# A change to a kernel

A Trainium2 kernel in raw Bass. Each change is traced through the code before it is run; then its result is given, and at the end why.

## The inputs

From the reference program:

~~~python
kernel_name = 'mk_decoder_postln_d1_seqx_r8_68d850'
~~~

The reference program's inputs, by name, type and shape:

~~~text
x: float32 [64, 64, 128]
ctx_768: float32 [64, 64, 96]
L0_attn_g1: float32 [128]
L0_attn_Wq: float32 [1024, 128]
L0_attn_Wkv: float32 [128, 128]
L0_attn_Wout: float32 [128, 1024]
L0_attn_g2: float32 [128]
L0_xattn_Wq: float32 [128, 1024]
L0_xattn_Wk: float32 [96, 1024]
L0_xattn_Wv: float32 [96, 1024]
L0_xattn_Wo: float32 [1024, 128]
L0_xattn_bo: float32 [128]
L0_ffn_Wr: float32 [8, 128]
L0_ffn_br: float32 [8]
L0_ffn_Wl1: float32 [8, 128, 512]
L0_ffn_bl1: float32 [8, 512]
L0_ffn_Wl2: float32 [8, 256, 128]
L0_ffn_bl2: float32 [8, 128]
L0_ffn_biases_N: float32 [8]
~~~

## The kernel

This version passes the check below. Parts that the changes do not touch are left out, as marked.

~~~python
from contextlib import ExitStack
import concourse.bass as bass
# ... lines 3 to 8 stand in the diff
P = 128
D = 128
SEQ = 64
PB = P // SEQ
HEADS = 16
DH = 64
# ... lines 15 to 21 stand in the diff
    TOK = x.shape[0]
    T = TOK // P
    CD = ctxT.shape[0]
    NE = wrT.shape[1]
    HID = wl2.shape[2] * P
    NH = HID // P
    GT = 4
    G = T // GT
    GN = GT * P
    W = NBLK * P
    HW = W // 2
    ctx = ExitStack()
    with ctx:
        def sb(name, shape, dt=F32):
            return ctx.enter_context(nc.sbuf_tensor(name, shape, dt))
        def sem(name):
# ... lines 38 to 44 stand in the diff
        euler = sb("euler", [P, 32])
        caps = sb("caps", [P, HEADS + 1])
        g1_sb = sb("g1_sb", [P, 1])
        g2_sb = sb("g2_sb", [P, D])
        bo_sb = sb("bo_sb", [P, D])
# ... lines 50 to 53 left out
        wkv_sb = sb("wkv_sb", [P, 2 * DH])
        wout_sb = sb("wout_sb", [P, NBLK, D])
# ... lines 56 to 58 left out
        xwo_sb = sb("xwo_sb", [P, NBLK, D])
        wr_sb = sb("wr_sb", [P, NE])
        wl1_hi, wl1_lo = sb("wl1_hi", [P, NE, 2 * HID], F32R), sb("wl1_lo", [P, NE, 2 * HID], F32R)
        wl2_sb = sb("wl2_sb", [P, NE, NH, D])
        bl1_sb = sb("bl1_sb", [P, NE, 2 * NH])
        bl2_sb = sb("bl2_sb", [NE, D])
        X = sb("X", [P, T, D])
        st = sb("st", [P, 6])
        mv = sb("mv", [P, 2, 2])
        ve = sb("ve", [P, 2, 1])
        rs = sb("rs", [P, 2, 1])
# ... lines 70 to 75 stand in the diff
        wide = sb("wide", [P, W + DH])
        ssq = sb("ssq", [P, HEADS + 1])
        rq = sb("rq", [P, HEADS + 1])
        rinv = sb("rinv", [P, HEADS + 1])
        qn = sb("qn", [P, W])
        kn = sb("kn", [P, PB, DH])
        QT = sb("QT", [P, 2, NBLK, P])
        KBD = sb("KBD", [P, 2, PB, NBLK, P])
        VBD = sb("VBD", [P, 2, PB, NBLK, P])
# ... lines 85 to 88 left out
        rL = sb("rL", [P, 2, HEADS])
        mx = sb("mx", [P, HEADS])
        st2 = sb("st2", [P, 6])
        mv2 = sb("mv2", [P, 2])
        ve2 = sb("ve2", [P, 1])
        rs2 = sb("rs2", [P, 1])
        r1 = sb("r1", [P, D])
        r2 = sb("r2", [P, D])
# ... lines 97 to 132 left out
        staged, split, consts = sem("staged"), sem("split"), sem("consts")
# ... lines 134 to 139 left out
                           xwv_lo[:, c * HW:(c + 1) * HW]))
        for n in range(NE):
            slices.append((wl1[:, n, :], P, wl1_hi[:, n, :], wl1_lo[:, n, :]))
# ... lines 143 to 152 stand in the diff
            "sh", "ex", "exs", "es", "er", "ew", "ewT_ps", "ewT", "bias", "init", "w1", "silu", "g", "w2", "acc",
            "st", "mv", "ve", "rstd", "yo", "out")}
        def pipeline(eng, body, first, last):
            for i in range(first):
                body(i, i % 2)
            with eng.Fori(first // 2, T // 2 - 1) as j:
                body(2 * j, 0)
                body(2 * j + 1, 1)
            for i in range(T - 2, last + 1):
                body(i, i % 2)
        A_FIRST, B_FIRST = 6, 4
        def ffn_loop(eng, group):
            group(0, 0)
            group(1, 1)
            with eng.Fori(1, G // 2 - 1) as j:
# ... lines 168 to 173 left out
            nc.vector.tensor_copy(seen[:, 1:2], seen[:, 0:1])
        def pool_copy(dst, src):
            one = ones[:, :]
# ... lines 177 to 182 stand in the diff
                return
            fn(t, (p - back) % 2)
        @block.sync
        def _(sp):
            x_v = x.rearrange("(t p) d -> p t d", p=P)
            sp.dma_start(X[:, 0:4, :], x_v[:, 0:4, :]).then_inc(x_first, 16)
# ... lines 189 to 191 left out
            for n, (src, rows, _, _) in enumerate(slices):
# ... lines 193 to 195 left out
                if n == 0:
                    sp.dma_start(wout_sb[:, :, :], woutT).then_inc(w_self, 16)
                    sp.dma_start(g2_sb[:, :], g2.partition_broadcast(P)).then_inc(w_self, 16)
                if n == 1:
                    sp.dma_start(X[:, 4:T, :], x_v[:, 4:T, :]).then_inc(x_rest, 16)
        @block.gpsimd
# ... lines 202 to 208 stand in the diff
            nc.gpsimd.memset(caps[:, HEADS:HEADS + 1], 1.0e12).then_inc(consts, 1)
            pool.wait_ge(consts, 6)
            nc.gpsimd.affine_select(out=ident[:, :], in_=ident[:, :], compare_op=ALU.is_equal, fill=0.0, base=0,
                                    pattern=[[-1, P]], channel_multiplier=1).then_inc(consts, 1)
            pool.wait_ge(consts, 7)
            nc.gpsimd.iota(iota8[:, :], pattern=[[1, NE]], base=0, channel_multiplier=0,
# ... lines 215 to 223 stand in the diff
            nc.gpsimd.dma_start(bo_sb[:, :], bo.partition_broadcast(P)).then_inc(w_cross, 16)
            nc.gpsimd.dma_start(wr_sb[:, :], wrT).then_inc(w_ffn, 16)
            nc.gpsimd.dma_start(br_sb[:, :], br.partition_broadcast(P)).then_inc(w_ffn, 16)
            nc.gpsimd.dma_start(bN_sb[:, :], bN.partition_broadcast(P)).then_inc(w_ffn, 16)
# ... lines 228 to 234 stand in the diff
            def norms(t, p):
                pool.wait_ge(a["ssq"], t + 1)
# ... lines 237 to 259 stand in the diff
                if later(t, 2):
                    pool.wait_ge(b["xT_ps"], t - 1)
                pool_copy(xs[:, p, :], X[:, bass.ds(t, 1), :].rearrange("q a d -> q (a d)"))\
                  .then_inc(b["xs"], 1)
            def cross_tail(t, p):
                pool.wait_ge(b["z3"], t + 1)
                nc.gpsimd.tensor_tensor(rs3[:, :], ve3[:, :], mhalf[:, 0:1], ALU.pow).then_inc(b["zrstd"], 1)
            def cross(i, p):
                if isinstance(i, int) and i == 0:
# ... lines 269 to 272 left out
            def group_front(g, p):
                pool.wait_ge(b["x2"], GT * (g + 1))
                if later(g, 1):
                    pool.wait_ge(f["xT_ps"], g)
                pool_copy(xg[:, :, :], X[:, bass.ds(g * GT, GT), :]).then_inc(f["xs"], 1)
# ... lines 278 to 292 left out
        def _(act):
            def x_T(t, p):
# ... lines 295 to 313 left out
            def q_T(t, p):
# ... lines 315 to 322 left out
                for c in range(2):
                    act.wait_ge(a["qT_ps"], 2 * t + c + 1)
                    nc.scalar.activation(QT[:, p, c * HBLK:(c + 1) * HBLK, :].rearrange("d a q -> d (a q)"),
                                         bank[4 + c][:, :], ACT.Copy).then_inc(a["qT"], 1)
            def exp_half(t, p, c):
                if later(t, 2):
                    act.wait_ge(a["pT_ps"], 2 * (t - 1))
                act.wait_ge(a["s"], 2 * t + c + 1)
                nc.scalar.activation(PR[:, p, c * HW:(c + 1) * HW], bank[6][:, :], ACT.Exp, scale=16.0)\
                  .then_inc(a["exp"], 1)
            def p_T(t, p, c):
                if later(t, 1):
                    act.wait_ge(a["o"], 2 * t)
                v = PT[:, :].rearrange("k (s a q) -> k s a q", s=PB, a=NBLK)
                act.wait_ge(a["pT_ps"], 2 * t + c + 1)
                nc.scalar.activation(v[:, :, c * HBLK:(c + 1) * HBLK, :],
                                     bank[4 + c][:, :].rearrange("k (a s q) -> k s a q", a=HBLK, s=PB),
                                     ACT.Copy).then_inc(a["pT"], 1)
            def o_T(t, p, s):
# ... lines 342 to 344 left out
                nc.scalar.activation(OT[:, :, s * SEQ:(s + 1) * SEQ],
                                     bank[7][:, :].rearrange("d (a q) -> d a q", a=NBLK), ACT.Copy)\
                  .then_inc(a["oT"], 1)
            def y_evac(t, p):
                act.wait_ge(a["y"], t + 1)
                if later(t, 1):
                    act.wait_ge(a["yn"], t)
                nc.scalar.activation(yS[:, :], bank[0][:, 0:D], ACT.Copy).then_inc(a["yS"], 1)
            act.wait_ge(w_self, 64)
            act.wait_ge(zeroed, 1)
# ... lines 355 to 369 stand in the diff
            act.wait_ge(a["x1"], T)
            act.wait_ge(b["zero"], 1)
            def bx_T(t, p):
                act.wait_ge(b["xT_ps"], t + 1)
                if later(t, 2):
                    act.wait_ge(b["q"], 2 * (t - 1))
                nc.scalar.activation(xT[:, p, :], bank[0][:, 0:P], ACT.Copy).then_inc(b["xT"], 1)
            def c_hi(t, p):
                act.wait_ge(b["ctx"], 16 * (t + 1))
                if later(t, 2):
                    act.wait_ge(b["v"], 2 * (t - 1))
                nc.scalar.activation(cT_hi[:, p, :], cT[:, p, :], ACT.Copy).then_inc(b["chi"], 1)
            def load_ctx(t, p):
                if later(t, 1):
                    act.wait_ge(b["ctx"], 16 * t)
                if later(t, 2):
                    act.wait_ge(b["k"], 2 * (t - 1))
# ... lines 387 to 399 stand in the diff
                    r = slice(h * DH, (h + 1) * DH)
                    k = nc.scalar.activation(KBD[r, p, :, c * HBLK:(c + 1) * HBLK, r],
                                             bank[2 + c][r, :].rearrange("d (a s k) -> d s a k", a=HBLK, s=PB),
                                             ACT.Copy)
                k.then_inc(b["kbd"], 1)
            def b_exp(t, p, c):
                act.wait_ge(b["sub"], 2 * t + c + 1)
                v = PR[:, p, c * HW:(c + 1) * HW]
                nc.scalar.activation(v, v, ACT.Exp, scale=DH ** -0.5).then_inc(b["exp"], 1)
            def b_oT(t, p):
                if later(t, 1):
                    act.wait_ge(b["y"], t)
                for c in range(2):
                    act.wait_ge(b["oT_ps"], 2 * t + c + 1)
                    nc.scalar.activation(OT[:, c * HBLK:(c + 1) * HBLK, :].rearrange("d a q -> d (a q)"),
                                         bank[4 + c][:, :], ACT.Copy).then_inc(b["oT"], 1)
            def b_pT(t, p):
                if later(t, 1):
                    act.wait_ge(b["pv"], 2 * t)
                for c in range(2):
                    act.wait_ge(b["pT_ps"], 2 * t + c + 1)
                    nc.scalar.activation(PT[:, c * HW:(c + 1) * HW], bank[4 + c][:, :], ACT.Copy)\
                      .then_inc(b["pT"], 1)
            def cross(i, p):
                if isinstance(i, int) and i == 0:
# ... lines 425 to 440 stand in the diff
                act.wait_ge(f["xT_ps"], g + 1)
                if later(g, 2):
                    act.wait_ge(f["sc_ps"], g - 1)
                    act.wait_ge(f["xlo"], g - 1)
                nc.scalar.activation(fT[:, p, :], bank[6][:, :], ACT.Copy).then_inc(f["xT"], 1)
                act.wait_ge(f["xT"], g + 1)
                if later(g, 2):
                    act.wait_ge(f["w1"], 2 * NH * NE * (g - 1))
                nc.scalar.activation(fT_hi[:, p, :], fT[:, p, :], ACT.Copy).then_inc(f["xhi"], 1)
            def front_ew(g, p):
# ... lines 451 to 453 left out
                nc.scalar.activation(ewT[:, :], bank[6][0:NE, :], ACT.Copy).then_inc(f["ewT"], 1)
            out_v = out.rearrange("(t p) d -> p t d", p=P)
            def store(g, p):
# ... lines 457 to 459 left out
                act.dma_start(out_v[:, bass.ds(g * GT, GT), :], yo[:, p, :, :]).then_inc(f["out"], 16)
# ... lines 461 to 467 left out
                      .then_inc(f["silu"], 1)
            def group(g, p):
# ... lines 470 to 476 stand in the diff
                    if n == 4 and later(g, 1):
                        store(g - 1, 1 - p)
# ... lines 479 to 484 left out
        def _(dve):
# ... lines 486 to 488 left out
            V.memset(VBD[:, :, :, 0, :], 0.0).then_inc(zeroed, 1)
            def split_slice(n):
# ... lines 491 to 494 left out
                V.tensor_tensor(lo, stage[0:rows, :], hi.bitcast(F32), ALU.subtract).then_inc(split, 1)
            def ln_a(t, p):
                V.bn_stats(st[:, :], X[:, bass.ds(t, 1), :].rearrange("q a d -> q (a d)")).then_inc(a["stats"], 1)
# ... lines 498 to 500 left out
                V.tensor_scalar(ve[:, p, :], mv[:, p, 1:2], EPS, None, ALU.add).then_inc(a["var"], 1)
            def ln_b(t, p):
                dve.wait_ge(a["rstd"], t + 1)
                if later(t, 2):
                    dve.wait_ge(a["xT_ps"], t - 1)
                V.tensor_scalar(xn[:, p, :], X[:, bass.ds(t, 1), :].rearrange("q a d -> q (a d)"), mv[:, p, 0:1],
                                rs[:, p, :], ALU.subtract, ALU.mult).then_inc(a["xn"], 1)
# ... lines 508 to 511 left out
            def sums(t, p):
# ... lines 513 to 517 left out
            def normalise(t, p):
                dve.wait_ge(a["pow"], t + 1)
                if later(t, 1):
                    dve.wait_ge(a["kn"], t)
                V.tensor_tensor(rinv[:, :], rq[:, :], caps[:, :], ALU.min).then_inc(a["cap"], 1)
                dve.wait_ge(a["cap"], t + 1)
                dve.wait_ge(a["vS"], t + 1)
                if later(t, 1):
                    dve.wait_ge(a["knT"], t)
                V.tensor_scalar(kn[:, :, :], bank[1][:, 0:DH].unsqueeze(1).broadcast_to([P, PB, DH]),
                                rinv[:, HEADS:HEADS + 1], None, ALU.mult).then_inc(a["kn"], 1)
                for c in range(2):
                    if later(t, 1):
                        dve.wait_ge(a["qT_ps"], 2 * t)
                    hs = slice(c * HEADS // 2, (c + 1) * HEADS // 2)
                    V.tensor_tensor(qn[:, c * HW:(c + 1) * HW].rearrange("q (h d) -> q h d", d=DH),
                                    bank[2 + c][:, :].rearrange("q (h d) -> q h d", d=DH),
                                    rinv[:, hs].unsqueeze(2).broadcast_to([P, HEADS // 2, DH]), ALU.mult)\
                     .then_inc(a["qn"], 1)
            def v_bd(t, p):
# ... lines 538 to 540 left out
                for s in range(PB):
                    for h in range(2):
                        v = V.tensor_copy(VBD[h * DH:(h + 1) * DH, p, s, 0, h * DH:(h + 1) * DH],
# ... lines 544 to 557 stand in the diff
                dve_wait(a["y1"], t + 1)
# ... lines 559 to 573 stand in the diff
                V.bn_aggr(mv3[:, :], st3[:, :]).then_inc(a["z2"], 1)
                dve.wait_ge(a["z2"], t + 1)
                V.tensor_scalar(ve3[:, :], mv3[:, 1:2], EPS, None, ALU.add).then_inc(a["z3"], 1)
            def tail_c(t, p):
                dve.wait_ge(a["zrstd"], t + 1)
                V.tensor_scalar(X[:, bass.ds(t, 1), :].rearrange("q a d -> q (a d)"), r1[:, :], mv3[:, 0:1],
                                rs3[:, :], ALU.subtract, ALU.mult).then_inc(a["x1"], 1)
# ... lines 581 to 587 stand in the diff
                    ln_a(0, 0)
                    ln_b(0, 0)
                    x_lo(0, 0)
# ... lines 591 to 605 stand in the diff
            pipeline(dve, body, A_FIRST, T + 3)
            V.memset(KBD[:, :, :, 1:NBLK, :], 0.0)
            V.memset(VBD[:, :, :, 1:NBLK, :], 0.0).then_inc(b["zero"], 1)
            def c_lo(t, p):
                dve.wait_ge(b["chi"], t + 1)
                if later(t, 2):
                    dve.wait_ge(b["v"], 2 * (t - 1))
                V.tensor_tensor(cT_lo[:, p, :], cT[:, p, :], cT_hi[:, p, :].bitcast(F32), ALU.subtract)\
                 .then_inc(b["clo"], 1)
            def b_max(t, p, c):
                dve.wait_ge(b["s"], 2 * t + c + 1)
                v = bank[6][:, :].rearrange("q (h k) -> q h k", k=SEQ)
                V.tensor_reduce(mx[:, 0:HEADS // 2], v, AX.X, ALU.max).then_inc(b["max"], 1)
                dve.wait_ge(b["max"], 2 * t + c + 1)
                if later(t, 2):
                    dve.wait_ge(b["pT_ps"], 2 * (t - 1))
# ... lines 622 to 638 stand in the diff
                 .then_inc(b["sum"], 1)
                dve.wait_ge(b["sum"], t + 1)
                V.reciprocal(rL[:, p, :], L[:, :]).then_inc(b["rl"], 1)
            def b_on(t, p, c):
                dve.wait_ge(b["pv"], 2 * t + c + 1)
                dve.wait_ge(b["rl"], t + 1)
                if later(t, 1):
                    dve.wait_ge(b["oT_ps"], 2 * t)
                hs = slice(c * HEADS // 2, (c + 1) * HEADS // 2)
                V.tensor_tensor(wide[:, c * HW:(c + 1) * HW].rearrange("q (h d) -> q h d", d=DH),
# ... lines 649 to 651 left out
            def b_tail_a(t, p):
                dve.wait_ge(b["y"], t + 1)
                V.tensor_tensor(r1[:, :], bank[1][:, 0:D], X[:, bass.ds(t, 1), :].rearrange("q a d -> q (a d)"),
                                ALU.add).then_inc(b["r"], 1)
                dve.wait_ge(b["r"], t + 1)
                V.tensor_tensor(r2[:, :], r1[:, :], bo_sb[:, :], ALU.add).then_inc(b["rb"], 1)
                dve.wait_ge(b["rb"], t + 1)
                V.bn_stats(st3[:, :], r2[:, :]).then_inc(b["z1"], 1)
                dve_wait(b["z1"], t + 1)
                V.bn_aggr(mv3[:, :], st3[:, :]).then_inc(b["z2"], 1)
                dve.wait_ge(b["z2"], t + 1)
                V.tensor_scalar(ve3[:, :], mv3[:, 1:2], EPS, None, ALU.add).then_inc(b["z3"], 1)
            def b_tail_b(t, p):
                dve.wait_ge(b["zrstd"], t + 1)
                V.tensor_scalar(X[:, bass.ds(t, 1), :].rearrange("q a d -> q (a d)"), r2[:, :], mv3[:, 0:1],
                                rs3[:, :], ALU.subtract, ALU.mult).then_inc(b["x2"], 1)
            dve.wait_ge(w_cross, 64)
            def cross(i, p):
                if isinstance(i, int) and i == 0:
# ... lines 671 to 682 stand in the diff
            dve.wait_ge(w_ffn, 96)
            def front(g, p):
                dve.wait_ge(f["xhi"], g + 1)
                if later(g, 2):
                    dve.wait_ge(f["w1"], 2 * NH * NE * (g - 1))
                V.tensor_tensor(fT_lo[:, p, :], fT[:, p, :], fT_hi[:, p, :].bitcast(F32), ALU.subtract)\
                 .then_inc(f["xlo"], 1)
            def router(g, p):
                shape = [P, GT, NE]
                dve.wait_ge(f["sc_ps"], g + 1)
                V.tensor_tensor(sc[:, :, :], bank[7][:, 0:GT * NE].rearrange("p (a b) -> p a b", a=GT),
                                br_sb[:, :].unsqueeze(1).broadcast_to(shape), ALU.add).then_inc(f["sc"], 1)
# ... lines 695 to 697 left out
                V.tensor_reduce(smax[:, :], sc[:, :, :], AX.X, ALU.max).then_inc(f["smax"], 1)
# ... lines 699 to 711 left out
                io = iota8[:, :].unsqueeze(1).broadcast_to(shape)
                V.tensor_tensor(sel[:, :, :], io, topf[:, :, 0:1].broadcast_to(shape), ALU.is_equal)
                V.tensor_tensor(sel1[:, :, :], io, topf[:, :, 1:2].broadcast_to(shape), ALU.is_equal)\
# ... lines 715 to 720 stand in the diff
                dve.wait_ge(f["exs"], g + 1)
                V.tensor_reduce(es[:, :], exs[:, :, :], AX.X, ALU.add).then_inc(f["es"], 1)
# ... lines 723 to 725 left out
                V.tensor_tensor(ew[:, p, :, :], exs[:, :, :], er[:, :].unsqueeze(2).broadcast_to(shape), ALU.mult)\
                 .then_inc(f["ew"], 1)
            def gates(g, n):
                q = n % 2
                for c in range(NH):
# ... lines 731 to 735 left out
                    V.scalar_tensor_tensor(out=gT[:, q, c, :], in0=bank[2 * c + 1][:, :],
                                           scalar=bl1_sb[:, n, NH + c:NH + c + 1], in1=sg[:, c, :],
                                           op0=ALU.add, op1=ALU.mult).then_inc(f["g"], 1)
# ... lines 739 to 753 left out
            def out_a(g):
# ... lines 755 to 763 left out
                V.tensor_scalar(fve[:, :], fmv[:, :, 1], EPS, None, ALU.add).then_inc(f["ve"], 1)
# ... lines 765 to 772 left out
            def group(g, p):
                more = not (isinstance(g, int) and g == G - 1)
                for n in range(NE):
# ... lines 776 to 782 left out
                    else:
                        if n == 1 and later(g, 1):
                            out_b(g - 1, 1 - p)
# ... lines 786 to 797 stand in the diff
            out_b(G - 1, 1)
        @block.tensor
        def _(pe):
            M = nc.tensor.matmul
            def three(out_, l_hi, l_lo, r_hi, r_lo):
                M(out_, l_hi, r_lo, start=True, stop=False)
                M(out_, l_lo, r_hi, start=False, stop=False)
# ... lines 805 to 812 stand in the diff
                if later(t, 1):
                    pe.wait_ge(a["kn"], t)
                M(bank[1][:, 0:2 * DH], xT[:, p, :], wkv_sb[:, :], start=True, stop=True).then_inc(a["kv"], 1)
                pe.wait_ge(a["xlo"], t + 1)
                if later(t, 1):
                    pe.wait_ge(a["qn"], 2 * t)
                for c in range(2):
                    s = slice(c * HW, (c + 1) * HW)
                    three(bank[2 + c][:, :], xT_hi[:, p, :], xT_lo[:, p, :], wq_hi[:, s], wq_lo[:, s])\
# ... lines 822 to 831 stand in the diff
                    pe.wait_ge(a["qn"], 2 * t + c + 1)
                    if later(t, 2):
                        pe.wait_ge(a["pT"], 2 * (t - 2) + c + 1)
                    for k in range(HBLK):
                        blk = c * HBLK + k
                        m = nc.tensor.transpose(bank[4 + c][:, k * P:(k + 1) * P], qn[:, blk * P:(blk + 1) * P],
                                                ident[:, :])
                    m.then_inc(a["qT_ps"], 1)
            def scores(t, p, c):
                pe.wait_ge(a["kbd"], t + 1)
# ... lines 842 to 852 stand in the diff
                if isinstance(t, int) and t + 1 >= T:
                    pe.wait_ge(a["qT"], 2 * T)
                else:
                    pe.wait_ge(a["qT"], 2 * (t + 1) + c + 1)
                for k in range(HBLK):
                    blk = c * HBLK + k
                    m = nc.tensor.transpose(bank[4 + c][:, k * P:(k + 1) * P], PR[:, p, blk * P:(blk + 1) * P],
                                            ident[:, :])
                m.then_inc(a["pT_ps"], 1)
            def values(t, p, s):
                pe.wait_ge(a["pT"], 2 * (t + 1))
                pe.wait_ge(a["v"], t + 1)
                if later(t, 1) or s:
                    pe.wait_ge(a["oT"], 2 * t + s)
                M(bank[7][:, :], VBD[:, p, s, 0, :], PT[:, s * HW:(s + 1) * HW], start=True, stop=True)\
# ... lines 868 to 897 stand in the diff
            pe.wait_ge(w_cross, 64)
            pe.wait_ge(split, 2 * CROSS_SPLITS)
            pe.wait_ge(b["zero"], 1)
            def bx_T(t, p):
                pe.wait_ge(b["xs"], t + 1)
                if later(t, 1):
                    pe.wait_ge(b["xT"], t)
                nc.tensor.transpose(bank[0][:, 0:P], xs[:, p, :], ident[:, :]).then_inc(b["xT_ps"], 1)
# ... lines 906 to 912 stand in the diff
                          start=True, stop=True)
                m.then_inc(b["q"], 1)
            def b_k(t, p, c):
                pe.wait_ge(b["ctx"], 16 * (t + 1))
                pe.wait_ge(b["qT"], 2 * t + c + 1)
                for k in range(HBLK):
                    blk = c * HBLK + k
                    m = M(bank[2 + c][:, k * P:(k + 1) * P], xwk_sb[:, blk * P:(blk + 1) * P], cT[:, p, :],
                          start=True, stop=True)
                m.then_inc(b["k"], 1)
            def b_v(t, p, c):
                pe.wait_ge(b["clo"], t + 1)
                pe.wait_ge(b["kbd"], 2 * t + c + 1)
# ... lines 926 to 928 left out
            def b_s(t, p, c):
                pe.wait_ge(b["qT"], 2 * t + c + 1)
                pe.wait_ge(b["kbd"], 2 * t + c + 1)
                if later(t, 1) or c:
                    pe.wait_ge(b["sub"], 2 * t + c)
                for k in range(HBLK):
                    for s in range(PB):
                        m = M(bank[6][s * SEQ:(s + 1) * SEQ, k * P:(k + 1) * P],
                              QT[:, p, c * HBLK + k, s * SEQ:(s + 1) * SEQ], KBD[:, p, s, c * HBLK + k, :],
                              start=True, stop=True)
                m.then_inc(b["s"], 1)
            def b_oT(t, p):
                pe.wait_ge(b["on"], 2 * (t + 1))
                for c in range(2):
                    pe.wait_ge(b["pT"], 2 * t + c + 1)
# ... lines 944 to 948 left out
            def b_pT(t, p):
                pe.wait_ge(b["exp"], 2 * (t + 1))
                for c in range(2):
                    if later(t, 1):
                        pe.wait_ge(b["oT"], 2 * (t - 1) + c + 1)
                    for k in range(HBLK):
                        blk = c * HBLK + k
                        m = nc.tensor.transpose(bank[4 + c][:, k * P:(k + 1) * P], PR[:, p, blk * P:(blk + 1) * P],
                                                ident[:, :])
                    m.then_inc(b["pT_ps"], 1)
            def b_y(t, p):
                pe.wait_ge(b["oT"], 2 * (t + 1))
                if later(t, 1):
                    pe.wait_ge(b["r"], t)
                for k in range(NBLK):
                    m = M(bank[1][:, 0:D], OT[:, k, :], xwo_sb[:, k, :], start=(k == 0), stop=(k == NBLK - 1))
# ... lines 965 to 971 stand in the diff
                    for s in range(PB):
                        blk = c * HBLK + k
                        m = M(bank[7][s * SEQ:(s + 1) * SEQ, k * P:(k + 1) * P],
                              PT[:, blk * P + s * SEQ:blk * P + (s + 1) * SEQ], VBD[:, p, s, blk, :],
                              start=True, stop=True)
                m.then_inc(b["pv"], 1)
# ... lines 978 to 997 stand in the diff
            pe.wait_ge(split, 2 * ALL_SPLITS)
            def front_x(g, p):
                pe.wait_ge(f["xs"], g + 1)
# ... lines 1001 to 1004 left out
                m.then_inc(f["xT_ps"], 1)
            def front_scores(g, p):
                pe.wait_ge(f["xT"], g + 1)
# ... lines 1008 to 1043 left out
            def group(g, p):
                more = not (isinstance(g, int) and g == G - 1)
                for n in range(NE):
# ... lines 1047 to 1050 left out
                        layer2(g, n - 1)
                    elif later(g, 1):
                        layer2(g - 1, NE - 1)
# ... lines 1054 to 1060 stand in the diff
                        if n == 7:
                            front_bias(g + 1, 1 - p)
            front_x(0, 0)
# ... lines 1064 to 1074 left out
    def lay(v, shape=None, order=None):
# ... lines 1076 to 1081 left out
    B, S, width = x.shape
    NE, _, H2 = L0_ffn_Wl1.shape
# ... lines 1084 to 1110 left out
~~~

## The check

Each version is built for the chip and then run in the instruction-level simulator with its race detector on. The run must end, and the outputs must be finite and agree with the reference within bounds. A version can fail by a data race, a semaphore race, a deadlock, NaN or inf, wrong values, a read of memory that it has not written, or a refusal by the build. The simulator fills memory that was never written with NaN and refuses most reads of bytes that still belong to an earlier tile.

## Change 1, to the kernel above

~~~diff
--- before.py
+++ after.py
@@ -3,6 +3,7 @@
 from concourse import mybir
 F32 = mybir.dt.float32
 F32R = mybir.dt.float32r
+BF16 = mybir.dt.bfloat16
 ALU = mybir.AluOpType
 ACT = mybir.ActivationFunctionType
 AX = mybir.AxisListType
@@ -15,7 +16,7 @@
 NBLK = HEADS * DH // P
 HBLK = NBLK // 2
 EPS = 1e-5
-NEG = -3.0e38
+FUTURE = -32768.0
 def later(t, n):
     return t >= n if isinstance(t, int) else True
 def decoder(nc, x, ctxT, g1, wqT, wkvT, woutT, g2, xwq, xwk, xwv, xwo, bo, wrT, br, wl1, bl1, wl2, bl2, bN, out):
@@ -38,7 +39,8 @@
             return ctx.enter_context(nc.semaphore(name))
         bank = [ctx.enter_context(nc.psum_tensor(f"bank{i}", [P, 512], F32)) for i in range(8)]
         ident = sb("ident", [P, P])
-        causal = sb("causal", [P, SEQ])
+        ident_b = sb("ident_b", [P, P], BF16)
+        causal = sb("causal", [P, HEADS // 2, SEQ], BF16)
         seen = sb("seen", [P, 2])
         ones = sb("ones", [P, 1])
         mhalf = sb("mhalf", [P, 32])
@@ -70,6 +72,7 @@
         xn = sb("xn", [P, 2, D])
         xs = sb("xs", [P, 2, D])
         yS = sb("yS", [P, D])
+        yg = sb("yg", [P, D])
         vS = sb("vS", [P, 2, DH])
         xT = sb("xT", [P, 2, P])
         xT_hi, xT_lo = sb("xT_hi", [P, 2, P], F32R), sb("xT_lo", [P, 2, P], F32R)
@@ -143,10 +146,10 @@
         SELF_SPLITS, CROSS_SPLITS, ALL_SPLITS = 2, 4, len(slices)
         a = {n: sem("a_" + n) for n in (
             "stats", "aggr", "var", "rstd", "xn", "xT_ps", "xT", "xhi", "xlo", "kv", "q", "sq", "vS", "v", "ssq", "pow",
-            "cap", "qn", "kn", "knT", "kbd", "qT_ps", "qT", "s", "exp", "mask", "sum", "rl", "norm", "pT_ps", "pT",
-            "o", "oT", "y", "yS", "y1", "y2", "y3", "yrstd", "yn", "yg", "yr", "z1", "z2", "z3", "zrstd", "x1")}
+            "cap", "qn", "kn", "knT", "kbd", "qT_ps", "qT", "s", "exp", "sum", "rl", "norm", "pT_ps", "pT",
+            "o", "oT", "y", "yS", "y1", "y2", "y3", "yrstd", "yn", "yr", "z1", "z2", "z3", "zrstd", "x1")}
         b = {n: sem("b_" + n) for n in (
-            "ctx", "chi", "clo", "xs", "xT_ps", "xT", "q", "qT", "k", "kbd", "v", "vbd", "s", "max", "sub", "exp",
+            "ctx", "chi", "clo", "xs", "xT_ps", "xT", "q", "qT", "k", "kbd", "v", "vbd0", "vbd1", "s", "max", "sub", "exp",
             "zero", "sum", "rl", "pT_ps", "pT", "pv", "on", "oT_ps", "oT", "y", "r", "rb", "z1", "z2", "z3", "zrstd", "x2")}
         f = {n: sem("f_" + n) for n in (
             "xs", "xT_ps", "xT", "xhi", "xlo", "sc_ps", "sc", "scb", "top", "topi", "topf", "sel1", "sel", "smax",
@@ -177,6 +180,16 @@
             if len(src.shape) == 3:
                 one = one.unsqueeze(2)
             return nc.gpsimd.tensor_tensor(dst, src, one.broadcast_to(list(src.shape)), ALU.mult)
+        def b_vbd(copy, eng, t, p, c):
+            eng.wait_ge(b["v"], 2 * t + c + 1)
+            if later(t, 2):
+                eng.wait_ge(b["pv"], 2 * (t - 2) + c + 1)
+            for s in range(PB):
+                for h in range(2):
+                    v = copy(VBD[h * DH:(h + 1) * DH, p, s, c * HBLK:(c + 1) * HBLK, h * DH:(h + 1) * DH],
+                             bank[2 + c][s * SEQ:(s + 1) * SEQ, :].rearrange("k (a h d) -> k a h d", a=HBLK, h=2)
+                             [:, :, h, :])
+            v.then_inc(b["vbd1" if c else "vbd0"], 1)
         def stage_of(fn, i, p, back):
             t = i - back
             if isinstance(t, int) and not 0 <= t < T:
@@ -202,7 +215,8 @@
         def _(pool):
             nc.gpsimd.memset(ident[:, :], 1.0).then_inc(consts, 1)
             nc.gpsimd.memset(ones[:, :], 1.0)
-            nc.gpsimd.memset(causal[:, :], 1.0).then_inc(consts, 1)
+            nc.gpsimd.memset(ident_b[:, :], 1.0)
+            nc.gpsimd.memset(causal[:, :, :], 0.0).then_inc(consts, 1)
             nc.gpsimd.memset(mhalf[:, :], -0.5).then_inc(consts, 1)
             nc.gpsimd.memset(euler[:, :], 2.718281828459045).then_inc(consts, 1)
             nc.gpsimd.memset(caps[:, 0:HEADS], 16.0e12).then_inc(consts, 1)
@@ -215,9 +229,13 @@
                            allow_small_or_imprecise_dtypes=True).then_inc(consts, 1)
             for h in range(PB):
                 pool.wait_ge(consts, 8 + h)
-                s = causal[h * SEQ:(h + 1) * SEQ, :]
-                nc.gpsimd.affine_select(out=s, in_=s, compare_op=ALU.is_ge, fill=0.0, base=0,
-                                        pattern=[[-1, SEQ]], channel_multiplier=1).then_inc(consts, 1)
+                c = causal[h * SEQ:(h + 1) * SEQ, :, :]
+                nc.gpsimd.affine_select(out=c, in_=c, compare_op=ALU.is_ge, fill=FUTURE, base=0,
+                                        pattern=[[0, HEADS // 2], [-1, SEQ]], channel_multiplier=1)\
+                  .then_inc(consts, 1)
+            pool.wait_ge(consts, 8 + PB)
+            nc.gpsimd.affine_select(out=ident_b[:, :], in_=ident_b[:, :], compare_op=ALU.is_equal, fill=0.0, base=0,
+                                    pattern=[[-1, P]], channel_multiplier=1).then_inc(consts, 1)
             nc.gpsimd.dma_start(xwq_sb[:, :], xwq).then_inc(w_cross, 16)
             nc.gpsimd.dma_start(xwk_sb[:, :], xwk).then_inc(w_cross, 16)
             nc.gpsimd.dma_start(xwo_sb[:, :, :], xwo).then_inc(w_cross, 16)
@@ -228,7 +246,7 @@
             nc.gpsimd.dma_start(wl2_sb[:, :, :, :], wl2).then_inc(w_ffn, 16)
             nc.gpsimd.dma_start(bl1_sb[:, :, :], bl1).then_inc(w_ffn, 16)
             nc.gpsimd.dma_start(bl2_sb[:, :], bl2).then_inc(w_ffn, 16)
-            pool.wait_ge(consts, 10)
+            pool.wait_ge(consts, 11)
             def ln_in(t, p):
                 pool.wait_ge(a["var"], t + 1)
                 nc.gpsimd.tensor_tensor(rs[:, p, :], ve[:, p, :], mhalf[:, 0:1], ALU.pow).then_inc(a["rstd"], 1)
@@ -237,23 +255,25 @@
                 if later(t, 1):
                     pool.wait_ge(a["cap"], t)
                 nc.gpsimd.tensor_tensor(rq[:, :], ssq[:, :], mhalf[:, 0:HEADS + 1], ALU.pow).then_inc(a["pow"], 1)
-            def mask(t, p):
-                pool.wait_ge(a["exp"], 2 * (t + 1))
+            def weights(t, p):
+                pool.wait_ge(a["rl"], t + 1)
                 v = PR[:, p, :].rearrange("q (h k) -> q h k", k=SEQ)
-                nc.gpsimd.tensor_tensor(v, v, causal[:, :].unsqueeze(1).broadcast_to([P, HEADS, SEQ]), ALU.mult)\
-                  .then_inc(a["mask"], 1)
-            def ln_out(t, p):
+                nc.gpsimd.tensor_tensor(v, v, rL[:, p, :].unsqueeze(2).broadcast_to([P, HEADS, SEQ]), ALU.mult)\
+                  .then_inc(a["norm"], 1)
+            def y_rstd(t, p):
                 pool.wait_ge(a["y3"], t + 1)
                 nc.gpsimd.tensor_tensor(rs2[:, :], ve2[:, :], mhalf[:, 0:1], ALU.pow).then_inc(a["yrstd"], 1)
+            def z_rstd(t, p):
                 pool.wait_ge(a["z3"], t + 1)
                 nc.gpsimd.tensor_tensor(rs3[:, :], ve3[:, :], mhalf[:, 0:1], ALU.pow).then_inc(a["zrstd"], 1)
             def body(i, p):
                 if isinstance(i, int) and i == 0:
                     ln_in(0, 0)
                 stage_of(ln_in, i, p, -1)
-                stage_of(ln_out, i, p, 4)
+                stage_of(y_rstd, i, p, 4)
                 stage_of(norms, i, p, 0)
-                stage_of(mask, i, p, 1)
+                stage_of(z_rstd, i, p, 4)
+                stage_of(weights, i, p, 1)
             pipeline(pool, body, A_FIRST, T + 3)
             def fetch(t, p):
                 pool.wait_ge(a["x1"], t + 1)
@@ -355,15 +375,15 @@
             def body(i, p):
                 if isinstance(i, int) and i == 0:
                     x_T(0, 0)
+                stage_of(q_T, i, p, 1)
                 stage_of(squares, i, p, 0)
-                stage_of(q_T, i, p, 1)
-                stage_of(x_T, i, p, -1)
                 stage_of(lambda t, q: exp_half(t, q, 0), i, p, 1)
                 stage_of(lambda t, q: p_T(t, q, 0), i, p, 2)
+                stage_of(lambda t, q: p_T(t, q, 1), i, p, 2)
                 stage_of(lambda t, q: exp_half(t, q, 1), i, p, 1)
-                stage_of(lambda t, q: p_T(t, q, 1), i, p, 2)
                 stage_of(y_evac, i, p, 3)
                 stage_of(lambda t, q: o_T(t, q, 0), i, p, 2)
+                stage_of(x_T, i, p, -1)
                 stage_of(lambda t, q: o_T(t, q, 1), i, p, 2)
             pipeline(act, body, A_FIRST, T + 3)
             act.dma_start(cT[:, 0, :], ctxT[:, 0:P]).then_inc(b["ctx"], 16)
@@ -387,13 +407,12 @@
                     act.wait_ge(b["chi"], t - 1)
                     act.wait_ge(b["clo"], t - 1)
                 act.dma_start(cT[:, p, :], ctxT[:, bass.ds(t * P, P)]).then_inc(b["ctx"], 16)
-            def b_q(t, p):
+            def b_q(t, p, c):
                 if later(t, 2):
                     act.wait_ge(b["s"], 2 * (t - 1))
-                for c in range(2):
-                    act.wait_ge(b["q"], 2 * t + c + 1)
-                    nc.scalar.activation(QT[:, p, c * HBLK:(c + 1) * HBLK, :].rearrange("d a q -> d (a q)"),
-                                         bank[2 + c][:, :], ACT.Copy).then_inc(b["qT"], 1)
+                act.wait_ge(b["q"], 2 * t + c + 1)
+                nc.scalar.activation(QT[:, p, c * HBLK:(c + 1) * HBLK, :].rearrange("d a q -> d (a q)"),
+                                     bank[2 + c][:, :], ACT.Copy).then_inc(b["qT"], 1)
             def b_k(t, p, c):
                 act.wait_ge(b["k"], 2 * t + c + 1)
                 for h in range(2):
@@ -425,16 +444,18 @@
                     load_ctx(1, 1)
                     c_hi(0, 0)
                     bx_T(0, 0)
-                stage_of(b_q, i, p, 0)
+                stage_of(lambda t, q: b_q(t, q, 0), i, p, 0)
+                stage_of(b_oT, i, p, 3)
                 stage_of(lambda t, q: b_exp(t, q, 0), i, p, 1)
+                stage_of(lambda t, q: b_q(t, q, 1), i, p, 0)
                 stage_of(lambda t, q: b_k(t, q, 0), i, p, 0)
-                stage_of(b_oT, i, p, 3)
                 stage_of(lambda t, q: b_exp(t, q, 1), i, p, 1)
+                stage_of(b_pT, i, p, 2)
                 stage_of(lambda t, q: b_k(t, q, 1), i, p, 0)
-                stage_of(b_pT, i, p, 2)
+                stage_of(bx_T, i, p, -1)
                 stage_of(c_hi, i, p, -1)
                 stage_of(load_ctx, i, p, -2)
-                stage_of(bx_T, i, p, -1)
+                stage_of(lambda t, q: b_vbd(nc.scalar.copy, act, t, q, 1), i, p, 0)
             pipeline(act, cross, B_FIRST, T + 2)
             act.wait_ge(w_ffn, 96)
             def front_x(g, p):
@@ -470,7 +491,7 @@
                 more = not (isinstance(g, int) and g == G - 1)
                 for n in range(NE):
                     silus(g, n)
-                    if n == 2 and more:
+                    if n == 1 and more:
                         front_x(g + 1, 1 - p)
                     if n == 6 and more:
                         front_ew(g + 1, 1 - p)
@@ -544,14 +565,11 @@
                                           vS[s * SEQ:(s + 1) * SEQ, p, :])
                 v.then_inc(a["v"], 1)
             def softmax(t, p):
-                dve.wait_ge(a["mask"], t + 1)
+                dve.wait_ge(a["exp"], 2 * (t + 1))
                 v = PR[:, p, :].rearrange("q (h k) -> q h k", k=SEQ)
                 V.tensor_reduce(L[:, :], v, AX.X, ALU.add).then_inc(a["sum"], 1)
                 dve.wait_ge(a["sum"], t + 1)
                 V.reciprocal(rL[:, p, :], L[:, :]).then_inc(a["rl"], 1)
-                dve.wait_ge(a["rl"], t + 1)
-                V.tensor_tensor(v, v, rL[:, p, :].unsqueeze(2).broadcast_to([P, HEADS, SEQ]), ALU.mult)\
-                 .then_inc(a["norm"], 1)
             def tail_a(t, p):
                 dve.wait_ge(a["yS"], t + 1)
                 V.bn_stats(st2[:, :], yS[:, :]).then_inc(a["y1"], 1)
@@ -559,15 +577,14 @@
                 V.bn_aggr(mv2[:, :], st2[:, :]).then_inc(a["y2"], 1)
                 dve.wait_ge(a["y2"], t + 1)
                 V.tensor_scalar(ve2[:, :], mv2[:, 1:2], EPS, None, ALU.add).then_inc(a["y3"], 1)
+                V.scalar_tensor_tensor(out=yg[:, :], in0=yS[:, :], scalar=mv2[:, 0:1], in1=g2_sb[:, :],
+                                       op0=ALU.subtract, op1=ALU.mult).then_inc(a["yn"], 1)
             def tail_b(t, p):
                 dve.wait_ge(a["yrstd"], t + 1)
-                V.tensor_scalar(r1[:, :], yS[:, :], mv2[:, 0:1], rs2[:, :], ALU.subtract, ALU.mult)\
-                 .then_inc(a["yn"], 1)
                 dve.wait_ge(a["yn"], t + 1)
-                V.tensor_tensor(r2[:, :], r1[:, :], g2_sb[:, :], ALU.mult).then_inc(a["yg"], 1)
-                dve.wait_ge(a["yg"], t + 1)
-                V.tensor_tensor(r1[:, :], r2[:, :], X[:, bass.ds(t, 1), :].rearrange("q a d -> q (a d)"), ALU.add)\
-                 .then_inc(a["yr"], 1)
+                V.scalar_tensor_tensor(out=r1[:, :], in0=yg[:, :], scalar=rs2[:, :],
+                                       in1=X[:, bass.ds(t, 1), :].rearrange("q a d -> q (a d)"),
+                                       op0=ALU.mult, op1=ALU.add).then_inc(a["yr"], 1)
                 dve.wait_ge(a["yr"], t + 1)
                 V.bn_stats(st3[:, :], r1[:, :]).then_inc(a["z1"], 1)
                 dve_wait(a["z1"], t + 1)
@@ -581,7 +598,7 @@
             dve.wait_ge(x_first, 16)
             for n in range(SELF_SPLITS):
                 split_slice(n)
-            dve.wait_ge(consts, 10)
+            dve.wait_ge(consts, 11)
             dve.wait_ge(w_self, 64)
             def body(i, p):
                 if isinstance(i, int) and i == 0:
@@ -591,15 +608,15 @@
                 if isinstance(i, int) and i == 3:
                     dve.wait_ge(x_rest, 16)
                 stage_of(ln_a, i, p, -1)
+                stage_of(sums, i, p, 0)
                 stage_of(tail_b, i, p, 4)
                 stage_of(ln_b, i, p, -1)
+                stage_of(softmax, i, p, 1)
+                stage_of(normalise, i, p, 0)
+                stage_of(v_bd, i, p, 1)
                 stage_of(tail_c, i, p, 4)
-                stage_of(v_bd, i, p, 1)
-                stage_of(sums, i, p, 0)
+                stage_of(tail_a, i, p, 3)
                 stage_of(x_lo, i, p, -1)
-                stage_of(normalise, i, p, 0)
-                stage_of(softmax, i, p, 1)
-                stage_of(tail_a, i, p, 3)
                 if isinstance(i, int) and i < 5:
                     for n in range(SELF_SPLITS + 2 * i, SELF_SPLITS + 2 * i + 2):
                         split_slice(n)
@@ -622,17 +639,6 @@
                 V.tensor_tensor(PR[:, p, c * HW:(c + 1) * HW].rearrange("q (h k) -> q h k", k=SEQ), v,
                                 mx[:, 0:HEADS // 2].unsqueeze(2).broadcast_to([P, HEADS // 2, SEQ]), ALU.subtract)\
                  .then_inc(b["sub"], 1)
-            def b_vbd(t, p, c):
-                dve.wait_ge(b["v"], 2 * t + c + 1)
-                if later(t, 2):
-                    dve.wait_ge(b["pv"], 2 * (t - 2) + c + 1)
-                for s in range(PB):
-                    for h in range(2):
-                        v = V.tensor_copy(
-                            VBD[h * DH:(h + 1) * DH, p, s, c * HBLK:(c + 1) * HBLK, h * DH:(h + 1) * DH],
-                            bank[2 + c][s * SEQ:(s + 1) * SEQ, :].rearrange("k (a h d) -> k a h d", a=HBLK, h=2)
-                            [:, :, h, :])
-                v.then_inc(b["vbd"], 1)
             def b_sum(t, p):
                 dve.wait_ge(b["exp"], 2 * (t + 1))
                 V.tensor_reduce(L[:, :], PR[:, p, :].rearrange("q (h k) -> q h k", k=SEQ), AX.X, ALU.add)\
@@ -671,12 +677,11 @@
                     c_lo(0, 0)
                 stage_of(lambda t, q: b_max(t, q, 0), i, p, 1)
                 stage_of(lambda t, q: b_max(t, q, 1), i, p, 1)
+                stage_of(b_sum, i, p, 1)
                 stage_of(b_tail_a, i, p, 3)
-                stage_of(b_sum, i, p, 1)
                 stage_of(lambda t, q: b_on(t, q, 0), i, p, 2)
-                stage_of(lambda t, q: b_vbd(t, q, 0), i, p, 0)
+                stage_of(lambda t, q: b_vbd(V.tensor_copy, dve, t, q, 0), i, p, 0)
                 stage_of(lambda t, q: b_on(t, q, 1), i, p, 2)
-                stage_of(lambda t, q: b_vbd(t, q, 1), i, p, 0)
                 stage_of(b_tail_b, i, p, 3)
                 stage_of(c_lo, i, p, -1)
             pipeline(dve, cross, B_FIRST, T + 2)
@@ -715,6 +720,8 @@
                  .then_inc(f["sel1"], 1)
                 dve.wait_ge(f["sel1"], g + 1)
                 V.tensor_tensor(sel[:, :, :], sel[:, :, :], sel1[:, :, :], ALU.add).then_inc(f["sel"], 1)
+            def router_weights(g, p):
+                shape = [P, GT, NE]
                 dve.wait_ge(f["sel"], g + 1)
                 dve.wait_ge(f["ex"], g + 1)
                 V.tensor_tensor(exs[:, :, :], ex[:, :, :], sel[:, :, :], ALU.mult).then_inc(f["exs"], 1)
@@ -786,12 +793,15 @@
                             dve.wait_ge(f["yo"], g)
                             init(g, p)
                         accumulate(g, n - 1, p)
+                    if n == 2 and more:
+                        front(g + 1, 1 - p)
                     if n == 3 and more:
-                        front(g + 1, 1 - p)
-                    if n == 4 and more:
                         router(g + 1, 1 - p)
+                    if n == 5 and more:
+                        router_weights(g + 1, 1 - p)
             front(0, 0)
             router(0, 0)
+            router_weights(0, 0)
             ffn_loop(dve, group)
             accumulate(G - 1, NE - 1, 1)
             out_a(G - 1)
@@ -805,8 +815,12 @@
                 return M(out_, l_hi, r_hi, start=False, stop=True)
             def x_T(t, p):
                 pe.wait_ge(a["xn"], t + 1)
-                if later(t, 2):
+                if later(t, 4):
+                    pe.wait_ge(a["yS"], t - 3)
+                elif t >= 2:
                     pe.wait_ge(a["kbd"], t - 1)
+                elif t == 1:
+                    pe.wait_ge(a["xT"], 1)
                 nc.tensor.transpose(bank[0][:, 0:P], xn[:, p, :], ident[:, :]).then_inc(a["xT_ps"], 1)
             def qkv(t, p):
                 pe.wait_ge(a["xT"], t + 1)
@@ -822,10 +836,10 @@
                         .then_inc(a["q"], 1)
             def qk_T(t, p):
                 pe.wait_ge(a["kn"], t + 1)
-                if later(t, 3):
+                if isinstance(t, int) and t == T - 1:
                     pe.wait_ge(a["yS"], t - 2)
                 else:
-                    pe.wait_ge(a["xT"], min(t + 2, T))
+                    pe.wait_ge(a["xT"], t + 2)
                 nc.tensor.transpose(bank[0][:, 0:P], kn[:, :, :].rearrange("q s d -> q (s d)"), ident[:, :])\
                   .then_inc(a["knT"], 1)
                 for c in range(2):
@@ -842,11 +856,12 @@
                 pe.wait_ge(a["qT"], 2 * t + c + 1)
                 if later(t, 1) or c:
                     pe.wait_ge(a["exp"], 2 * t + c)
+                M(bank[6][:, :], ident_b[:, :], causal[:, :, :].rearrange("q h k -> q (h k)"), start=True, stop=False)
                 for k in range(HBLK):
                     for s in range(PB):
                         m = M(bank[6][s * SEQ:(s + 1) * SEQ, k * P:(k + 1) * P],
                               QT[:, p, c * HBLK + k, s * SEQ:(s + 1) * SEQ], KBD[:, p, s, 0, :],
-                              start=True, stop=True)
+                              start=False, stop=(k == HBLK - 1))
                 m.then_inc(a["s"], 1)
             def p_T(t, p, c):
                 pe.wait_ge(a["norm"], t + 1)
@@ -868,30 +883,29 @@
                     .then_inc(a["o"], 1)
             def project(t, p):
                 pe.wait_ge(a["oT"], 2 * (t + 1))
-                if isinstance(t, int) and t + 4 >= T:
-                    pe.wait_ge(a["xT"], T)
-                    pe.wait_ge(a["kbd"], min(t + 3, T))
+                if isinstance(t, int) and t >= T - 2:
+                    pe.wait_ge(a["yS"], t)
                 else:
-                    pe.wait_ge(a["xT"], t + 5)
+                    pe.wait_ge(a["kbd"], t + 3)
                 for k in range(NBLK):
                     m = M(bank[0][:, 0:D], OT[:, k, :], wout_sb[:, k, :], start=(k == 0), stop=(k == NBLK - 1))
                 m.then_inc(a["y"], 1)
-            pe.wait_ge(consts, 10)
+            pe.wait_ge(consts, 11)
             pe.wait_ge(w_self, 64)
             pe.wait_ge(split, 2 * SELF_SPLITS)
             pe.wait_ge(zeroed, 1)
             def body(i, p):
                 if isinstance(i, int) and i == 0:
                     x_T(0, 0)
+                stage_of(qk_T, i, p, 1)
                 stage_of(qkv, i, p, 0)
-                stage_of(qk_T, i, p, 1)
-                stage_of(x_T, i, p, -1)
                 stage_of(lambda t, q: scores(t, q, 0), i, p, 1)
                 stage_of(lambda t, q: p_T(t, q, 0), i, p, 2)
+                stage_of(lambda t, q: p_T(t, q, 1), i, p, 2)
                 stage_of(lambda t, q: scores(t, q, 1), i, p, 1)
-                stage_of(lambda t, q: p_T(t, q, 1), i, p, 2)
                 stage_of(project, i, p, 3)
                 stage_of(lambda t, q: values(t, q, 0), i, p, 2)
+                stage_of(x_T, i, p, -1)
                 stage_of(lambda t, q: values(t, q, 1), i, p, 2)
             pipeline(pe, body, A_FIRST, T + 3)
             pe.wait_ge(a["x1"], T)
@@ -906,7 +920,7 @@
             def b_q(t, p, c):
                 pe.wait_ge(b["xT"], t + 1)
                 if later(t, 1):
-                    pe.wait_ge(b["vbd"], 2 * (t - 1) + c + 1)
+                    pe.wait_ge(b["vbd1" if c else "vbd0"], t)
                 for k in range(HBLK):
                     blk = c * HBLK + k
                     m = M(bank[2 + c][:, k * P:(k + 1) * P], xwq_sb[:, blk * P:(blk + 1) * P], xT[:, p, :],
@@ -965,7 +979,7 @@
                 m.then_inc(b["y"], 1)
             def b_pv(t, p, c):
                 pe.wait_ge(b["pT"], 2 * t + c + 1)
-                pe.wait_ge(b["vbd"], 2 * t + c + 1)
+                pe.wait_ge(b["vbd1" if c else "vbd0"], t + 1)
                 if later(t, 1) or c:
                     pe.wait_ge(b["on"], 2 * t + c)
                 for k in range(HBLK):
@@ -978,20 +992,20 @@
             def cross(i, p):
                 if isinstance(i, int) and i == 0:
                     bx_T(0, 0)
+                stage_of(lambda t, q: b_s(t, q, 0), i, p, 1)
                 stage_of(lambda t, q: b_q(t, q, 0), i, p, 0)
-                stage_of(lambda t, q: b_s(t, q, 0), i, p, 1)
+                stage_of(b_oT, i, p, 3)
                 stage_of(lambda t, q: b_q(t, q, 1), i, p, 0)
+                stage_of(lambda t, q: b_s(t, q, 1), i, p, 1)
                 stage_of(lambda t, q: b_k(t, q, 0), i, p, 0)
-                stage_of(b_oT, i, p, 3)
-                stage_of(lambda t, q: b_s(t, q, 1), i, p, 1)
+                stage_of(b_y, i, p, 3)
+                stage_of(b_pT, i, p, 2)
                 stage_of(lambda t, q: b_k(t, q, 1), i, p, 0)
-                stage_of(b_pT, i, p, 2)
-                stage_of(b_y, i, p, 3)
+                stage_of(bx_T, i, p, -1)
                 stage_of(lambda t, q: b_pv(t, q, 0), i, p, 2)
                 stage_of(lambda t, q: b_v(t, q, 0), i, p, 0)
                 stage_of(lambda t, q: b_pv(t, q, 1), i, p, 2)
                 stage_of(lambda t, q: b_v(t, q, 1), i, p, 0)
-                stage_of(bx_T, i, p, -1)
             pipeline(pe, cross, B_FIRST, T + 2)
             pe.wait_ge(b["x2"], T)
             pe.wait_ge(w_ffn, 96)
@@ -1054,7 +1068,7 @@
                     if more:
                         if n == 1:
                             front_x(g + 1, 1 - p)
-                        if n == 3:
+                        if n == 2:
                             front_scores(g + 1, 1 - p)
                         if n == 6:
                             front_ew(g + 1, 1 - p)
~~~

### Trace

1. Hunks in diff order.
- BF16 added; NEG becomes FUTURE = -32768.
- `ident_b` [128,128] bf16; `causal` becomes [128,8,64] bf16; `yg` [128,128] fp32.
- Semaphores a["mask"] and a["yg"] go; b["vbd"] splits into vbd0 and vbd1; shared helper `b_vbd`.
- Pool: causal/ident_b setup, consts target 10→11; `mask` replaced by `weights`; `ln_out` split into `y_rstd` and `z_rstd`; new order.
- ACT: self order, `b_q` per half, cross order with `b_vbd(...,1)`, FFN front_x at n==1.
- DVE: softmax without the multiply, tail_a/tail_b fused through yg, self and cross order, FFN front n==2, router n==3, router_weights n==5.
- PE: bank 0 waits in x_T, qk_T and project; a mask matmul in scores (bank 6); self and cross order; front_scores n==2.

2. The consts count. The memsets bring it to 6 (ident, causal, mhalf, euler, caps twice). The ident select makes 7 and iota 8. The two causal halves wait 8 and 9 and give 9 and 10. `pool.wait_ge(consts, 8 + PB)` is 10, and the ident_b select gives 11. The ident_b memset has no increment of its own, but it precedes the counted causal memset, and its reader stands behind `pool.wait_ge(consts, 8 + PB)`. PE, DVE and Pool all wait 11, and only Pool increments.

3. Mask values. In each half, channel q and key k keep 0.0 when q - k >= 0, otherwise FUTURE, which bf16 holds exactly. Identity times causal gives bank[6][q, h*64+k], which is 8*64 = 512 columns, one bank. Score block k writes columns k*128.., two heads of 64, so the layouts agree. Kept scores get +0. Masked ones become about -32768, and `scale=16.0` takes Exp to 0. Each row keeps its diagonal, so L is positive.

4. Does start=False accumulate correctly? The mask matmul has start=True over 128 partitions and the whole bank. The Trainium skill's PSUM page says such a matmul clears the bits of the bank on the quadrants written and sets them on its columns, and later matmuls without the flag add. The two s halves occupy quadrants 0-1 and 2-3, and no second start=True falls inside. The last k alone carries stop, which that page says has no observable effect. Both mask operands are bf16 and the output is fp32. Overwriting bank 6 is guarded by `pe.wait_ge(a["exp"], 2 * t + c)`.

5. Bank 0. The PE order in body i is qk_T(i-1), project(i-3), x_T(i+1).
- x_T(1) in body 0 follows x_T(0) and waits xT 1. x_T(2) in body 1 follows qk_T(0) and waits kbd 1. x_T(3) waits kbd 2. x_T(4) in body 3 follows project(0) and waits yS 1.
- qk_T(t) in body t+1 follows x_T(t+1) and waits xT t+2. For t = T-1 there is no such x_T; the last writer is project(T-4), and yS t-2 = T-3 covers it.
- project(t) in body t+3 follows qk_T(t+2) and waits kbd t+3; t = T-3 gives kbd T. project(T-2) follows project(T-3) and waits yS T-2; project(T-1) waits yS T-1.
Every predecessor is evacuated, in the Fori trips too.

6. Banks 4, 5 and 7. qk_T(t) follows p_T(t-2) and waits pT 2(t-2)+c+1. p_T(i-2,c) follows qk_T(i-1) and waits qT 2(t+1)+c+1, with 2T at the end. values waits oT 2t+s.

7. `weights` on Pool writes PR in place. Its wait on rl follows sum, so the DVE read is finished. p_T waits norm, and the next exp into the same slot waits pT_ps. rL[p] is rewritten by softmax(t+2), after exp(t+2), after pT_ps for t, after norm t+1. The operands are all SBUF, which Pool may access.

8. tail_a and tail_b. `V.scalar_tensor_tensor(out=yg` reads mv2 after the y2 wait, and tail_b waits yn before reading yg and yrstd before rs2. tail_b(t) in body t+4 comes before tail_a(t+1) in the same body, and its waits on yn, yrstd and yr follow the reads of mv2, ve2 and yg, so yg, mv2 and ve2 are not overwritten early. y_evac(t) waits yn t, which now follows the last read of yS. (yS-mean)*g2*rstd + X is the old value.

9. Could the self orders deadlock? Middle trip i:
- DVE: ln_a(i+1), sums(i), tail_b(i-4), ln_b(i+1), softmax(i-1), normalise(i), v_bd(i-1), tail_c(i-4), tail_a(i-3), x_lo(i+1).
- ACT: q_T(i-1), squares(i), exp0, p_T twice, exp1, y_evac(i-3), o_T0, x_T(i+1), o_T1.
- sums(i) needs qkv(i), which needs x_lo(i), done in trip i-1. softmax needs scores(i-1,1), behind p_T(i-2), whose norm comes from Pool's trip i-1. normalise(i) needs qT_ps from qk_T(i-1), first on PE. tail_a needs project(i-3), whose oT is from trip i-1. x_lo needs ACT x_T, after y_evac. Pool's y_rstd, norms, z_rstd, weights follow DVE production.
- v_bd now follows sums. Does squares wait on it? That line is left out; vS is [P, 2, DH], two slots, so nothing printed requires waiting for v_bd(i-1).
No printed cycle.

10. Cross. vbd0 is incremented by DVE only and vbd1 by ACT only, once per t. b_q(t,c) waits t, b_pv(t,c) waits t+1. ACT's half writes blocks 4..7 of VBD, and DVE's writes 0..3. The zeroing memsets end in b["zero"], on which ACT waits. Reuse waits pv 2(t-2)+c+1. ACT may read PSUM and write SBUF; the 64-partition shift is the one DVE already made, and the Trainium skill does not say whether ACT differs there.

11. Cross order. ACT's final b_vbd(i,1) waits for b_v(i,1), last on PE in trip i. PE gets there through b_pv(i-2,1), needing on 2t+1 from DVE's b_on(i-2,0), which needs only b_pv(i-2,0) and earlier work. DVE's b_vbd(i,0) needs b_v(i,0), behind b_pv(i-2,0). b_sum(i-1), now before b_tail_a, needs b_exp(i-1,1), behind ACT's b_k(i,0) and PE's b_k(i,0), which need b_q(i,0). PE's b_k(i,1) gets qT from ACT's b_q(i,1). load_ctx(i+2) needs b_k(i,1), earlier on PE. Banks 4/5 alternate b_oT(i-3) then b_pT(i-2), both engines alike, behind oT 2(t-1)+c+1. It advances.

12. FFN. ACT evacuates front_x after silus(g,1), PE produces it at n==1; scores at n==2 feed DVE's front (xhi, ready) and router at n==3. sel survives to router_weights at n==5, whose waits for sel and ex remain; front_ew is at n==6. fT still waits sc_ps and xlo, and fT_hi and fT_lo still wait w1. The bank 7 guard in front_scores is left out; init(g) precedes on DVE at n==1.

13. Space grows by 256 + 768 + 512 bytes per partition; the total cannot be formed from the printed lines.

14. No fault was found. The riskiest new access is the shared start flag in bank 6, closed by the mask matmul covering all 128 partitions and 512 columns before the start=False matmuls. Bank 0 is next, closed by the three rewritten waits. The forecast is a pass, with residual risk in unseen waits.

Verdict before the run: it passes the check (chance of passing: 83 in 100).

### Result

The version passed the check.

## Why change 1 passed

A near version failed with a data race:

~~~text
RaceCondition: Single-core race (core 0)
READ(yg) without proper synchronization with prior op WRITE(yg) which is DVE instruction #878, but this READ is only synchronized with DVE instructions through #877.
Prior Instruction I-2407 : DVE TensorScalarPtr out=[dt.float32@yg_set:[[128, 128], [1, 128]]] in=[dt.float32@yS_set:[[128, 128], [1, 128]], dt.float32@mv2_set:[[2, 128], [1, 1]], dt.float32@g2_sb_set:[[128, 128], [1, 128]]] op0=AluOpType.subtract reverse0=False op1=AluOpType.mult reverse1=False apply_transpose=False is_tensor_scalar_addr=False is_scalar_tensor_tensor=True is_tensor_tensor_scan=False negate_second_output=False  update:S[a_yn]++1
[cut]
~~~

From that version to this one:

~~~diff
--- before.py
+++ after.py
@@ -582,4 +582,5 @@
             def tail_b(t, p):
                 dve.wait_ge(a["yrstd"], t + 1)
+                dve.wait_ge(a["yn"], t + 1)
                 V.scalar_tensor_tensor(out=r1[:, :], in0=yg[:, :], scalar=rs2[:, :],
                                        in1=X[:, bass.ds(t, 1), :].rearrange("q a d -> q (a d)"),
~~~

The place most easily broken is the fused post-norm on DVE. `tail_a` issues the `ve2` instruction, which increments a["y3"], and then the `scalar_tensor_tensor` that writes `yg` and increments a["yn"]. `tail_b` reads `yg` on the same engine.

At the drain its first wait, on a["yrstd"], does not cover that write. Pool's `y_rstd` itself waits only on a["y3"], so at the drain, where `stage_of` drops `ln_in` and its wait on a["var"], yrstd proves DVE work only up to the `ve2` instruction. `dve.wait_ge(a["yn"], t + 1)` in `tail_b` closes the gap.

The near version differs by that line alone. Its message names the write of `yg` as DVE #878, updating `S[a_yn]++1`, and says the read is synchronized only through #877. That fits `ve2` being #877 (likely, since the message does not print it).

The deciding rule is in the message, and a skill page supports it: DVE program order alone does not make a same-engine read-after-write safe. That page also reports that one intervening DVE op removes the stale read. In the printed order `x_lo`, `ln_a` and `sums` usually intervene. At the drain, where `stage_of` drops them, `tail_b` for T-1 follows `tail_a` with no printed DVE instruction between. What the chip would do there was not run.

The trace in hindsight. The forecast was right. Step 8 decided it: "tail_b waits yn before reading yg and yrstd before rs2". It did not show that at the drain yrstd alone stops one instruction short.

Step 12 is false in "scores at n==2 feed DVE's front": `front` waits f["xhi"] and reads fT and fT_hi; of the two, only `router` waits f["sc_ps"].

Recounts agree: consts 11, bank 0 waits, 256 + 768 + 512 bytes, blocks 0..3 and 4..7.

Step 5 rests on left-out lines for what kbd evacuates, step 9 for squares and sums, step 12 for the bank 7 guard and what init does. The pass settles these, the left-out space total and ACT's 64-partition shift for the checker; no chip run is shown.

To carry over. When fused DVE instructions hand a new buffer to a later DVE instruction, check that an explicit drain stands between them, or that the reader waits on the writer's own semaphore, on that of a later DVE instruction, or on another engine that had itself waited for one of these: a round trip through another engine proves only the DVE work that the other engine had waited for by then.
